# A change to a kernel

A Trainium2 kernel in raw Bass. Each change is traced through the code before it is run; then its result is given, and at the end why.

## The inputs

From the reference program:

~~~python
kernel_name = 'mk_gnn_resnorm_d4_gnn_r16_df1ee5'
~~~

The reference program's inputs, by name, type and shape:

~~~text
x: float32 [6250, 128]
src: int32 [106250]
dst: int32 [106250]
edge_attr_128: float32 [106250, 128]
edge_attr_3: float32 [106250, 3]
L0_gnn_W: float32 [128, 128]
L0_gnn_attn_l: float32 [128]
L0_gnn_attn_r: float32 [128]
L1_gnn_global_feat: float32 [1, 128]
L1_gnn_W_c: float32 [384, 128]
L1_gnn_b_c: float32 [128]
L1_gnn_W1: float32 [128, 128]
L1_gnn_b1: float32 [128]
L1_gnn_W2: float32 [128, 128]
L1_gnn_b2: float32 [128]
L1_gnn_W3: float32 [128, 128]
L1_gnn_b3: float32 [128]
L2_gnn_W1: float32 [128, 128]
L2_gnn_as1: float32 [128]
L2_gnn_ad1: float32 [128]
L2_gnn_We1: float32 [3, 128]
L2_gnn_ae1: float32 [128]
L2_gnn_b1: float32 [128]
L2_gnn_g1: float32 [128]
L2_gnn_be1: float32 [128]
L2_gnn_W2: float32 [128, 128]
L2_gnn_as2: float32 [128]
L2_gnn_ad2: float32 [128]
L2_gnn_We2: float32 [3, 128]
L2_gnn_ae2: float32 [128]
L2_gnn_b2: float32 [128]
L2_gnn_g2: float32 [128]
L2_gnn_be2: float32 [128]
L2_gnn_W3: float32 [128, 128]
L2_gnn_as3: float32 [128]
L2_gnn_ad3: float32 [128]
L2_gnn_We3: float32 [3, 128]
L2_gnn_ae3: float32 [128]
L2_gnn_b3: float32 [128]
L2_gnn_g3: float32 [128]
L2_gnn_be3: float32 [128]
L3_gnn_W1: float32 [5, 128, 128]
L3_gnn_b1: float32 [5, 128]
L3_gnn_W2: float32 [5, 128, 128]
L3_gnn_b2: float32 [5, 128]
L3_gnn_bn1_g: float32 [5, 128]
L3_gnn_bn1_b: float32 [5, 128]
L3_gnn_bn2_g: float32 [5, 128]
L3_gnn_bn2_b: float32 [5, 128]
L3_gnn_bn3_g: float32 [5, 128]
L3_gnn_bn3_b: float32 [5, 128]
~~~

## The kernel

This version passes the check below. Parts that the changes do not touch are left out, as marked.

~~~python
from contextlib import ExitStack
import concourse.bass as bass
from concourse import mybir
F32 = mybir.dt.float32
BF16 = mybir.dt.bfloat16
F16 = mybir.dt.float16
F32R = mybir.dt.float32r
I32 = mybir.dt.int32
ALU = mybir.AluOpType
ACT = mybir.ActivationFunctionType
AX = mybir.AxisListType
P = 128
N = 6250
E = 106250
D = 128
NB = -(-N // P)
GB = 5
NBP = -(-NB // (2 * GB)) * 2 * GB
NP = NBP * P
W = 4
TE = W * P
T = -(-E // TE)
TP = T + 1
U = 16
NG = 8
RT = 16
# ... lines 27 to 30 left out
K = -(-(T + NB - 1) // U) * U
KJ = -(-K // P)
KP = KJ * P
KW = KP * W
# ... lines 35 to 38 left out
PE_LAG, DVE_LAG, ACT_LAG = 7, 8, 6
# ... lines 40 to 43 left out
FIRST = 14
EARLY = 86
STORED = T // 2
RUN = 16
NV = -(-(W * T) // RUN)
NH = 3
PAIR = 2
C = D + 4
DEN, FS, MAX, ER = 0, 1, D + 1, D + 2
R = D + 1
RC = D + 2
# ... lines 55 to 61 left out
ET = W * T
DUMP = NB * P
BINS = NB + 1
HT = ET // 2
# ... lines 66 to 68 left out
RG = 4
# ... lines 70 to 74 left out
AT = -(-E // P)
# ... lines 76 to 87 left out
GS = 4
GROUPS = -(-NB // GS)
XE = 3
X0 = 2 * GROUPS - 2
assert X0 + -(-NB // XE) + 2 < NB
PAD_DST = NBP * P
L2VECS = ("b", "g", "be")
GVECS = ("b1", "b2", "bn1_g", "bn1_b", "bn2_g", "bn2_b", "bn3_g", "bn3_b")
def build(nc, a, out):
    ctx = ExitStack()
    with ctx:
        pe, dve, act, pool, sp = nc.tensor, nc.vector, nc.scalar, nc.gpsimd, nc.sync
        def sb(name, cols, dt=F32, parts=P):
# ... lines 101 to 107 stand in the diff
        mask_rows = dram("mask_rows", (KP + NG, P, TE), BF16)
        tail_rows = dram("tail_rows", (L1U * P, D))
        gat_rows = dram("gat_rows", (NP, RC))
        gathered = dram("gathered_0", (T // PAIR, P, PAIR * W * RC))
        sums_t = dram("sums_t", (P, NP))
        by_src = dram("by_src", (ET * P, RC))
        counts = dram("counts", ((NB + 1) * P * NWIN, WD), F16)
        adj = counts.rearrange("(i p w) c -> i p (w c)", p=P, w=NWIN)
        of_steps = dram("of_steps", (2, P, AK))
        step_rows = dram("step_rows", (2, AK), I32)
        joint = dram("joint", (1, 1))
        joint_at = dram("joint_at", (1, 1), I32)
        sorted_ids = dram("sorted_ids", (ET, 2 * P))
        X = sb("x_nodes", NBP * D)
        XTa = sb("xT_a", NP)
        XTb = sb("xT_b", NP)
        ident = sb("ident", P)
# ... lines 125 to 129 left out
        vec = sb("vectors", 128)
        aff = sb("affine", 2)
# ... lines 132 to 135 left out
        rows5 = [sb(f"rows5_{h}", GB * D) for h in range(2)]
        Wcur = sb("w_cur", D + 2)
# ... lines 138 to 140 left out
        er0 = sb("er_0", NBP)
# ... lines 142 to 145 left out
        S = gsb("state", NBP * C)
# ... lines 147 to 151 left out
        src_cols = gsb("src_cols", ET)
        dst_cols = gsb("dst_cols", ET)
        Wext = gsb("w_ext", 4 * (D + 2))
        src_idx = gsb("src_idx", ET, I32)
        extra = gsb("extra_counts", NV * NBP, F16)
        staging = gsb("gat_stage", 2 * GB * RC)
        gst = [staging[:, h * GB * RC:(h + 1) * GB * RC] for h in range(2)]
        al_cols = gsb("al_cols", 4 * KW + AHEAD * W)
        ring = gsb("ring", RT * W * RC)
# ... lines 161 to 172 left out
        PS = ctx.enter_context(nc.psum_tensor("ps", [P, 8 * 512], F32))
# ... lines 174 to 198 left out
        def end_phase(pool_dmas=()):
            for name, count in pool_dmas:
                pool.wait_ge(q[name], count)
            if pool_dmas:
                pool.dma_reset(sem_range)
            nc.all_engine_barrier(sems_to_clear=sem_range)
        def settled(eng):
            eng.sem_inc(q["open"], 1)
        class Serial:
            def __init__(self):
                self.counts = {"chain": 0, "load2": 0}
                self.last = ()
            def wait(self, eng):
                for name in self.last:
                    eng.wait_ge(q[name], self.counts[name])
            def together(self, *steps):
                for eng in {id(eng): eng for eng, *_ in steps}.values():
                    self.wait(eng)
                after = set()
                for eng, ins, *inc in steps:
                    name = "load2" if eng is pool and inc else "chain"
                    ins().then_inc(q[name], *(inc or [1]))
                    self.counts[name] += (inc or [1])[0]
                    after.add(name)
                self.last = tuple(sorted(after))
            def __call__(self, *step):
                self.together(step)
        def xb(t, c=D):
            return t[:, :].rearrange("p (b c) -> p b c", c=c)
        Xb, Sb = xb(X), xb(S, C)
        Sf = Sb[:, :, FS:FS + D]
        row = lambda v: v.rearrange("(a n) -> a n", a=1)
        col = lambda v: v.rearrange("(n a) -> n a", a=1)
        VB = {}
        def vcol(name):
            if name not in VB:
# ... lines 235 to 240 stand in the diff
                                           fill=1.0, base=0, pattern=[[-1, P]], channel_multiplier=1))
        s(pool, lambda: pool.iota(iota_p[:, :], pattern=[[0, 1]], base=0, channel_multiplier=1,
                                  allow_small_or_imprecise_dtypes=True))
# ... lines 244 to 283 stand in the diff
            load(Wst[:, i * D:(i + 1) * D], w)
        load(vcol("gf"), a["L1_gnn_global_feat"].rearrange("a n -> n a"))
        for v in ("b_c", "b1", "b2", "b3"):
            load(vcol("L1" + v), col(a["L1_gnn_" + v]))
        for l in range(3):
            for v in L2VECS:
                load(vcol(f"L2{v}{l}"), col(a[f"L2_gnn_{v}{l + 1}"]))
        g0 = len(VB)
        for l in range(GIN):
            for v in GVECS:
# ... lines 294 to 348 stand in the diff
        s(dve, lambda: dve.tensor_copy(XTb[0:1, 3072:3072 + T], firsts))
        s(dve, lambda: dve.tensor_tensor(start_row[:, 0:T], start_row[:, 0:T], XTb[0:1, 3072:3072 + T], ALU.add))
        s(dve, lambda: dve.memset(start_row[:, T:TP], float(T + NB - 1)))
# ... lines 352 to 375 stand in the diff
        s(dve, lambda: dve.tensor_copy(dlocB, dlocR))
# ... lines 377 to 395 stand in the diff
        s(dve, lambda: dve.tensor_scalar(tabR[:, 2 * KJ:3 * KJ], tcol, float(T - 1), 1.0, ALU.min, ALU.add))
        s(dve, lambda: dve.tensor_copy(tI, tcol))
        s(dve, lambda: dve.tensor_scalar(tI, tI, RT - 1, None, ALU.bitwise_and))
        s(dve, lambda: dve.tensor_copy(tabR[:, KJ:2 * KJ], tI))
        s(dve, lambda: dve.tensor_scalar(tabR[:, KJ:2 * KJ], tabR[:, KJ:2 * KJ], float(W * RC), None, ALU.mult))
        s(pe, lambda: pe.transpose(PS[0:3 * KJ, 0:P], tabR, ident[:, :]))
        s(dve, lambda: dve.tensor_copy(rows5[0][0:3 * KJ, 0:P].bitcast(I32), PS[0:3 * KJ, 0:P]))
        steptab = XTb[0:1, 0:3 * KP].bitcast(I32)
        s.together(*[(sp, lambda r=r, o=r * KP: sp.dma_start(
            steptab[:, o:o + KP].rearrange("a (j p) -> a j p", p=P),
            rows5[0][r * KJ:(r + 1) * KJ, 0:P].bitcast(I32)), 16) for r in range(3)])
        rowtab = lambda r, o, n=K: steptab[:, r * KP + o:r * KP + o + n]
        of_row = lambda t, c, i: t[:, :].rearrange("a (k c) -> a k c", c=c)[:, :, i]
        s.together((dve, lambda: dve.memset(act_tab[:, :], 0)), (dve, lambda: dve.memset(dve_tab[:, :], 0)),
                   (dve, lambda: dve.memset(pe_tab[:, :], 0)))
        s(dve, lambda: dve.memset(of_row(act_tab, 2, 1), T))
        s.together(*[(dve, lambda t=t, c=c, i=i, r=r, lead=lead: dve.tensor_copy(
            of_row(t, c, i)[:, PAD - lead:PAD - lead + K], rowtab(r, 0)))
            for t, c, wanted in ((act_tab, 2, ACT_ROWS), (dve_tab, 4, DVE_ROWS), (pe_tab, 1, PE_ROWS)) for i, (r, lead) in enumerate(wanted)])
        s(dve, lambda: dve.memset(change, 0.0))
# ... lines 416 to 423 stand in the diff
        for l in range(3):
            w0 = VB[f"We{l}0"]
            s(pe, lambda: pe.matmul(PS[:, 3 * l:3 * l + 3], vcol(f"ae{l}").to_broadcast([P, P]),
# ... lines 427 to 449 stand in the diff
            hits = [XTa[:, i * size:(i + 1) * size] for i in range(15)] + \
                [XTb[:, i * size:(i + 1) * size] for i in range(15)] + \
                [ring[:, i * size:(i + 1) * size] for i in range(20)]
            hit = [v.bitcast(BF16) for v in hits]
            assert len(hit) >= BINS
            block = al_cols[:, 0:HT].bitcast(BF16)
            strip = al_cols[:, 416:512].bitcast(BF16)
            earlier = al_cols[:, 512:576].bitcast(BF16)
            choose = al_cols[:, 576:608].bitcast(F16)
            below, lower = al_cols[:, 640:768], al_cols[:, 768:896]
            count, cum = S[:, ET:2 * ET], S[:, 5 * KW:5 * KW + ET]
            whole = count.bitcast(I32)
# ... lines 462 to 466 left out
            def constants():
# ... lines 468 to 473 left out
                s.wait(pe)
                s.wait(dve)
            def count_bins():
# ... lines 477 to 483 left out
                m.then_inc(q["product"], 1)
# ... lines 485 to 492 left out
            def bin_starts():
                dve.wait_ge(q["product"], 1)
# ... lines 495 to 505 left out
            def rank_bins():
                s.wait(pe)
                for b in range(BINS):
                    if b >= 4:
                        pe.wait_ge(q["summed"], b - 3)
                    for h in range(2):
                        to = PS[:, b % 4 * 1024 + h * 512:b % 4 * 1024 + h * 512 + HT]
# ... lines 513 to 532 left out
        def edge_scores(s):
            def to_cols(src, dst):
                s.together(*[(pe, lambda i=i: pe.transpose(PS[:, 2048 + i * P:2048 + (i + 1) * P],
                                                           src[:, i * P:(i + 1) * P], ident[:, :]))
                             for i in range(KJ * W)])
                s(dve, lambda: dve.tensor_copy(dst.rearrange("p (j k w) -> p j w k", j=KJ, w=W),
                                               PS[:, 2048:2048 + KW].rearrange("p (j w k) -> p j w k", j=KJ, w=W)))
# ... lines 540 to 549 left out
        def extra_counts(s):
# ... lines 551 to 569 left out
            def make(v):
                if v == 0:
                    s.wait(act)
                if v >= 8:
                    act.wait_ge(q["product"], v - 7)
# ... lines 575 to 579 left out
            for r in range(NV):
                for i in range(masks_before(r), masks_before(r + 1)):
                    make_masks(i)
                dve.wait_ge(q["product"], (r + 1) * RUN)
                dve.tensor_copy(extra[:, r * NBP:(r + 1) * NBP], PS[:, r % 4 * 512:r % 4 * 512 + NBP]
                                ).then_inc(q["evac"], 1)
            for v in range(ET):
# ... lines 587 to 590 left out
                pe.matmul(PS[:, r % 4 * 512:r % 4 * 512 + NBP], one[v % 8][:, 0:P], one[v % 8][:, P:size],
                          start=v % RUN == 0, stop=v % RUN == RUN - 1).then_inc(q["product"], 1)
# ... lines 593 to 595 left out
        def masks_before(r):
            groups = ET // L1U
            return 0 if r == 0 else min(NMADE, LATE - BEGIN + (r - 1) * RUN * (groups - LATE) // ET)
        def load_numbers(i):
            b = i % MADE
            if i >= MADE:
                sp.wait_ge(q[f"st{b}"], 16 * (i // MADE))
            sp.dma_start(made[b].rearrange("p (s e) -> p s e", e=TE),
                         dloc_rows[i * MS:(i + 1) * MS, :].rearrange("(a s) e -> a s e", a=1)
                         .to_broadcast([P, MS, TE])).then_inc(q[f"dl{b}"], 16)
# ... lines 606 to 609 left out
        def store_masks(i):
            b = i % MADE
            sp.wait_ge(q["m_ready"], i + 1)
            sp.dma_start(mask_rows[i * MS:(i + 1) * MS, :, :].rearrange("s p e -> p s e"),
                         made[b].rearrange("p (s e) -> p s e", e=TE)).then_inc(q[f"st{b}"], 16)
        def sort_rows():
# ... lines 616 to 622 left out
            for g in range(n):
# ... lines 624 to 628 left out
                src = rows_of[g * L1U * P:(g + 1) * L1U * P, :] if g < n - 1 else tail_rows
                for eng in (sp, act):
                    if g >= RG:
                        eng.wait_ge(q[f"rows{b}"], 16 * L1U * (g // RG))
                sp.dma_start(buf(b)[:, :, 0:D], tiled(src)).then_inc(q[f"ld{b}"], 16)
# ... lines 634 to 637 left out
                for o, t in ((D, src_cols), (D + 1, dst_cols)):
                    act.activation(buf(b)[:, :, o], t[:, g * L1U:(g + 1) * L1U], ACT.Copy).then_inc(q["stage"], 1)
# ... lines 640 to 643 left out
                pool.wait_ge(q["stage"], 2 * (g + 1))
# ... lines 645 to 650 left out
            for b in range(MADE):
                sp.wait_ge(q[f"st{b}"], 16 * len(range(b, NMADE, MADE)))
# ... lines 653 to 718 left out
        def adjacency_steps():
# ... lines 720 to 785 left out
            full = AT // P
# ... lines 787 to 812 left out
            s.wait(sp)
# ... lines 814 to 820 left out
        def turn():
            with pe.Fori(0, HALF) as it:
                for h in range(2):
                    pe.wait_ge(q["stage"], it * 2 + h + 1)
                    pe.wait_ge(q["evac"], it * 2 + h + 1)
                    for u in range(GB):
                        pe.transpose(PS[:, h * 1024 + u * D:h * 1024 + (u + 1) * D],
                                     rows5[h][:, u * D:(u + 1) * D], ident[:, :]).then_inc(q["mm"], 1)
        def node_to_feature(t, c, dst):
            src = group_src(t, c)
            pe.sem_inc(q["mm"], 2 * GB)
            dve.sem_inc(q["evac"], 2)
            with act.Fori(0, HALF) as it:
                for h in range(2):
                    act.wait_ge(q["mm"], it * (2 * GB) + (h + 1) * GB)
                    act.activation(rows5[h][:, :].rearrange("p (b c) -> p b c", c=D), src(it * 2 + h),
                                   ACT.Copy).then_inc(q["stage"], 1)
            turn()
            with dve.Fori(0, HALF) as it:
                for h in range(2):
                    dve.wait_ge(q["mm"], it * (2 * GB) + (h + 3) * GB)
                    dve.tensor_copy(dst[:, bass.ds((it * 2 + h) * (GB * P), GB * P)],
                                    PS[:, h * 1024:h * 1024 + GB * P]).then_inc(q["evac"], 1)
            end_phase()
        def feature_to_node(src, t, c, func, scale, shift):
            pe.sem_inc(q["mm"], 2 * GB)
            dve.sem_inc(q["evac"], 2)
            with act.Fori(0, HALF) as it:
                for h in range(2):
                    act.wait_ge(q["mm"], it * (2 * GB) + (h + 1) * GB)
                    act.activation(rows5[h][:, :], src[:, bass.ds((it * 2 + h) * (GB * P), GB * P)],
                                   func, bias=shift, scale=scale).then_inc(q["stage"], 1)
            turn()
            with dve.Fori(0, HALF) as it:
                for h in range(2):
                    dve.wait_ge(q["mm"], it * (2 * GB) + (h + 3) * GB)
# ... lines 857 to 860 left out
        def linear(src, w, dst, bias, func=None, scale=None, shift=None, second=None, norm=None):
            if func is not None:
                with act.Fori(0, NCH // 2) as it:
                    for h in range(2):
                        act.wait_ge(q["mm"], it * 2 + h + 1)
                        act.activation(rows5[h][:, 0:CH], src[:, bass.ds((it * 2 + h) * CH, CH)], func,
                                       bias=shift, scale=scale).then_inc(q["stage"], 1)
# ... lines 868 to 927 left out
        def conv_out(bias, gamma, beta):
# ... lines 929 to 936 left out
            def stage(it, h):
                dve.wait_ge(q["mm"], it * (2 * GB) + (h + 1) * GB)
                settled(dve)
                dve.tensor_tensor(rows5[h][:, :].rearrange("p (b c) -> p b c", c=D), group_src(S, C)(it * 2 + h),
                                  w[:, bass.ds((it * 2 + h) * GB, GB)].rearrange("p (b a) -> p b a", a=1)
                                  .to_broadcast([P, GB, D]), ALU.mult).then_inc(q["stage"], 1)
# ... lines 943 to 967 left out
        def layer_norm():
            st = XTa[:, 0:6 * NBP]
# ... lines 970 to 1013 left out
        def project(keep):
            if keep:
                dve.memset(Sb[:, :, DEN], 1.0).then_inc(q["memset"], 1)
            W2 = D + 2
# ... lines 1018 to 1022 left out
            def stage(g, h):
                act.wait_ge(q["mm"], g + 1)
                act.activation(rows5[h][:, :], XTa[:, bass.ds(g * (GB * P), GB * P)],
                               ACT.Identity, bias=aff[:, 1:2], scale=aff[:, 0:1]).then_inc(q["stage"], 1)
            def rows_out(it, h):
                act.wait_ge(q["mm"], it * 2 + h + 3)
                act.wait_ge(q[f"st{h}"], it * 16 + 16)
                for b0, n in ((0, 3), (3, GB - 3)):
                    v = PS[:, h * 1024 + b0 // 3 * 512:h * 1024 + b0 // 3 * 512 + n * W2]
                    act.activation(gst[h][:, b0 * RC:(b0 + n) * RC].rearrange("p (b c) -> p b c", c=RC)[:, :, 1:RC],
                                   v.rearrange("p (b c) -> p b c", c=W2)[:, :, 0:R], ACT.Copy
                                   ).then_inc(q["out"], 1)
# ... lines 1035 to 1053 left out
            with dve.Fori(0, HALF) as it:
                for h in range(2):
                    dve.wait_ge(q["out"], (it * 2 + h) * 2 + 6)
                    for b0, n in ((0, 3), (3, GB - 3)):
                        o = h * 1024 + b0 // 3 * 512
                        v = PS[:, o:o + n * W2].rearrange("p (b c) -> p b c", c=W2)
                        st = S[:, bass.ds((it * 2 + h) * (GB * C) + b0 * C, n * C)] \
                            .rearrange("p (b c) -> p b c", c=C)
                        if keep:
                            dve.tensor_copy(st[:, :, FS:FS + D], v[:, :, 0:D])
                            dve.tensor_scalar(st[:, :, MAX:MAX + 1], v[:, :, D:D + 1], cur[:, 3:4], None, ALU.add)
                            to = st[:, :, ER:ER + 1]
                        else:
                            to = er0[:, b0:][:, bass.ds((it * 2 + h) * GB, n)].rearrange("p (b a) -> p b a", a=1)
                        last = dve.tensor_copy(to, v[:, :, D + 1:D + 2])
# ... lines 1069 to 1082 left out
        def counts_of(eng, regs):
            to = count_regs[eng.engine][0:len(regs)]
# ... lines 1085 to 1127 left out
        def gather_first_layer(begin, end):
            first, pairs = begin // PAIR, (end - begin) // PAIR
# ... lines 1130 to 1144 left out
            def load(it, g):
                sp.dma_start(ring[:, g * W * RC:(g + 1) * W * RC],
                             gathered[bass.ds(it * (RT // PAIR // 2) + g // PAIR // 2, 1), :,
                                      g % PAIR * W * RC:(g % PAIR + 1) * W * RC].rearrange("a p c -> (a p) c")
                             ).then_inc(q[f"rows{g}"], 16)
# ... lines 1150 to 1190 left out
        NODE, COL, BLOCK = range(3, 6)
        LIMIT = {BC: (0, NB * C), SLOT: (0, (RT - 1) * W * RC), NEED: (1, T), NODE: (0, NB * P), COL: (0, ET - W),
                 BLOCK: (FS, NB * C + FS)}
        def pipeline(eng, body, lag, table, rows, every, first=None, U=U, K=K):
# ... lines 1195 to 1220 left out
        def gat_edges(al0, streamed=False, turn=None):
# ... lines 1222 to 1275 left out
            def store_counts(n, u, later):
                for x in range(STREAMS):
                    act.wait_ge(q["out"], n * STREAMS + x + 1)
                    act.dma_start(counts[bass.ds(store_at[later % 2 * STREAMS + x], P, step=NWIN), :],
                                  evicted[u % 2 * STREAMS + x]).then_inc(q[f"st{u % 2 * STREAMS + x}"], 16)
            def pe_body(n, u, have, look):
# ... lines 1282 to 1289 left out
                if have(7):
# ... lines 1291 to 1297 left out
                    m.then_inc(q["product"], 1)
# ... lines 1299 to 1317 left out
            def dve_body(n, u, have, look):
                m = sm[u % 8]
                if have(0):
# ... lines 1321 to 1325 left out
                    dve.tensor_tensor_reduce(out=m[:, 0:TE], in0=spread(u)[:, 0:TE],
                                             in1=mask[g], scale=1.0,
                                             scalar=m[:, TE + 1:TE + 2], op0=ALU.add, op1=ALU.min,
                                             accum_out=m[:, TE:TE + 1]).then_inc(q["masked"], 1)
                if have(8):
                    v = (u - 8) % U
                    st = S[:, bass.ds(look(BC, -DVE_LAG), R)]
                    dve.wait_ge(q["product"], n - 7)
# ... lines 1334 to 1354 left out
            def act_body(n, u, have, look):
# ... lines 1356 to 1367 left out
                if have(6):
                    v = (u - 6) % U
                    act.wait_ge(q["transposed"], n - 5)
                    if have(10):
                        act.wait_ge(q["product"], n - 9)
                    act.activation(pw[v % 4], bank(BP + v % 2, TE), ACT.Copy).then_inc(q["pw_ready"], 1)
# ... lines 1374 to 1396 left out
            if not streamed:
                for i in range(2 * STREAMS):
                    act.wait_ge(q[f"st{i}"], 16 * K // 2)
# ... lines 1400 to 1402 left out
        def source_sums():
            dve.memset(S[:, :], 0.0).then_inc(q["memset"], 1)
# ... lines 1405 to 1412 left out
            def load(g, h, done=None):
                if done is not None:
                    sp.wait_ge(q["product"], done)
                    sp.wait_ge(q["stage"], g * 2 - 6)
                sp.dma_start(ring[:, h * group:(h + 1) * group].rearrange("p (t c) -> p t c", c=RC),
                             by_src[bass.ds(g * (RG * TE), RG * TE), :].rearrange("(t p) c -> p t c", p=P)
                             ).then_inc(q[f"ld{h}"], 16)
            for h in range(RG):
                load(h, h)
            loads, pairs = T // RG, (EARLY - FIRST) // PAIR
# ... lines 1423 to 1431 left out
            with act.Fori(0, T // RT) as it:
                for h in range(RG):
                    act.wait_ge(q[f"ld{h}"], it * 16 + 16)
                    v = ring[:, h * group:(h + 1) * group].rearrange("p (t c) -> p t c", c=RC)
                    for o, to in ((D, src_cols), (D + 1, dst_cols)):
                        act.activation(to[:, bass.ds((it * RG + h) * (RG * W), RG * W)], v[:, :, o], ACT.Copy
                                       ).then_inc(q["stage"], 1)
            def pe_body(n, u, have, look):
# ... lines 1440 to 1445 left out
                m.then_inc(q["product"], 1)
            def dve_body(n, u, have, look):
                if have(0):
                    dve.wait_ge(q["stage"], look(NEED, 0))
                    if have(4):
                        dve.wait_ge(q["product"], n - 3)
# ... lines 1452 to 1456 left out
                if have(2):
                    v = (u - 2) % SU
                    st = S[:, bass.ds(look(BLOCK, -2), D)]
                    dve.wait_ge(q["product"], n - 1)
                    if have(3):
                        dve.wait_ge(q["summed"], n - 2)
                    dve.tensor_tensor(st, st, bank(v % 4, D), ALU.add).then_inc(q["summed"], 1)
# ... lines 1464 to 1467 left out
        def second_layer(l, following):
# ... lines 1469 to 1476 left out
            def rectify(w):
                if w >= 2:
                    act.wait_ge(q["mm"], w - 1)
                act.activation(rows5[w % 2][:, 0:width_of(w)], XTa[:, w * WD:w * WD + width_of(w)], ACT.Relu,
                               bias=aff[:, 1:2], scale=aff[:, 0:1]).then_inc(q["stage"], 1)
# ... lines 1482 to 1493 left out
            def pe_program():
                for w in range(NWIN):
                    pe.wait_ge(q["stage"], w + 1)
# ... lines 1497 to 1501 left out
            def dve_program():
                for w in range(NWIN):
                    dve.wait_ge(q["mm"], w + 1)
                    settled(dve)
                    dve.bn_stats(stat[:, w * 6:w * 6 + 6], bank(w % 4, min(WD, N - w * WD))).then_inc(q["stats"], 1)
# ... lines 1507 to 1514 left out
        def aggregate(l, first):
# ... lines 1516 to 1525 left out
            def sp_program():
                sp.dma_start(wst(7), a["L3_gnn_W2"][bass.ds(l, 1), :, :].rearrange("a i o -> (a i) o")
                             ).then_inc(q["load"], 16)
                for n in range(2 * NB):
                    k, i = divmod(n, NB)
                    before = n - len(part0) if k == 0 else n - len(part1) if i >= len(part1) else NB - 1
                    if n == NB:
                        sp.wait_ge(q["stage"], GROUPS)
# ... lines 1534 to 1536 left out
                    c0, c1 = edges[k]
                    sp.dma_start(tile_at(n), adj[i, :, c0:c1]).then_inc(q[sem_at(n)], 16)
                sp.wait_ge(q["load"], 16)
            def pieces(n, begin, end):
                k, i = divmod(n, NB)
                c0, c1 = edges[k]
# ... lines 1543 to 1546 left out
            def ready(eng, n):
                eng.wait_ge(q[sem_at(n)], 16 * use_at(n))
                if n >= 2:
                    eng.wait_ge(q["product"], n - 1)
            def dve_widen(n):
                k, i = divmod(n, NB)
                c0, c1 = edges[k]
# ... lines 1554 to 1563 left out
            def act_widen(n):
                k, i = divmod(n, NB)
                c0, c1 = edges[k]
# ... lines 1567 to 1571 left out
            def rectify(g):
# ... lines 1573 to 1575 left out
                act.activation(rows5[g % 2][:, 0:n], XTb[:, g * GS * P:g * GS * P + n], ACT.Copy if first else ACT.Relu,
                               **({} if first else dict(bias=aff[:, 1:2], scale=aff[:, 0:1]))).then_inc(q["stage"], 1)
# ... lines 1578 to 1580 left out
            def high(g):
                act.wait_ge(q["mm"], g + 1)
                act.activation(of(g, 0), space(g).rearrange("p (b c) -> p b c", c=D), ACT.Copy).then_inc(q["act_a"], 1)
# ... lines 1584 to 1648 left out
            def turn_group(g):
                pe.wait_ge(q["stage"], g + 1)
                if g >= 2:
                    pe.wait_ge(q["evac"], g - 1)
                for j in range(len(blocks_of(g))):
                    m = pe.matmul(space(g)[:, j * D:(j + 1) * D], rows5[g % 2][:, j * P:(j + 1) * P], wst(6),
                                  start=True, stop=True)
                m.then_inc(q["mm"], 1)
# ... lines 1657 to 1663 left out
            def product(n):
# ... lines 1665 to 1677 left out
                m.then_inc(q["product"], 1)
            def pe_program():
                turn_group(0)
                turn_group(1)
                for n in range(2 * NB):
# ... lines 1683 to 1686 left out
                        if n >= X0 and e < NB:
                            extra_sums(e)
                    if n == NB - 1:
                        s.wait(pe)
                    if n % NB == NB - 1:
                        for w in parts[n // NB]:
                            for x in range(3):
                                m = pe.matmul(bank_of(w), V3[0:NV, x * D:(x + 1) * D],
                                              run_hit[0:NV, w * WD:w * WD + width_of(w)], start=False, stop=x == 2)
                            m.then_inc(q["summed"], 1)
            sp_program()
            act_program()
            dve_program()
# ... lines 1700 to 1712 stand in the diff
        adjacency_steps()
        node_to_feature(S, C, XTb)
        s = Serial()
        s.together((sp, lambda: sp.dma_start(sums_t[:, :], XTb[:, :]), 16), (dve, lambda: dve.memset(S[:, :], 0.0)))
        s.together((dve, lambda: dve.memset(Sb[:, :, MAX], EMPTY)),
                   (dve, lambda: dve.tensor_copy(Sb[:, :, ER], er0[:, :])))
        s.wait(dve)
        end_phase()
        gat_edges(0, streamed=True)
        def divide_state():
            s = Serial()
            den = XTb[:, 0:NBP]
            s(dve, lambda: dve.tensor_scalar(den, Sb[:, :, DEN], 1e-9, None, ALU.max))
# ... lines 1726 to 1736 left out
        def softplus_layer(src, w, dst, bias, tmp):
# ... lines 1738 to 1741 left out
            with pe.Fori(0, NCH // 2) as it:
                for h in range(2):
                    pe.wait_ge(q["evac"], it * 2 + h + 1)
                    pe.matmul(bank(h, CH), w, chunk(src, it * 2 + h), start=True, stop=True).then_inc(q["mm"], 1)
            def read(i, h):
                dve.wait_ge(q["mm"], i + 3)
                dve.tensor_scalar(chunk(dst, i), bank(h, CH), bias, None, ALU.add).then_inc(q["evac"], 1)
            def minus_abs(i):
                dve.wait_ge(q["evac"], i + 3)
                dve.scalar_tensor_tensor(chunk(tmp, i), chunk(dst, i), -1.0, chunk(dst, i), ALU.mult, ALU.min
                                         ).then_inc(q["stage"], 1)
# ... lines 1753 to 1761 left out
            for i, v in enumerate(parts):
                act.wait_ge(q["stage"], (i + 1) * NCH // 4)
# ... lines 1764 to 1771 left out
        linear(XTa, wst(0), S, c1, second=(XTb, wst(1)))
# ... lines 1773 to 1800 left out
        s.wait(sp)
# ... lines 1802 to 1806 left out
        s.wait(sp)
# ... lines 1808 to 1834 left out
        s.wait(sp)
# ... lines 1836 to 1847 left out
        S = sb("last_state", NBP * C)
# ... lines 1849 to 1852 left out
        sp.dma_start(out[0:full * P, :].rearrange("(b p) f -> p b f", p=P), Xb[:, 0:full, :]).then_inc(q["out"], 16)
        sp.dma_start(out[full * P:N, :], Xb[0:N - full * P, full, :]).then_inc(q["out"], 16)
# ... lines 1855 to 1874 left out
~~~

## The check

Each version is built for the chip and then run in the instruction-level simulator with its race detector on. The run must end, and the outputs must be finite and agree with the reference within bounds. A version can fail by a data race, a semaphore race, a deadlock, NaN or inf, wrong values, a read of memory that it has not written, or a refusal by the build. The simulator fills memory that was never written with NaN and refuses most reads of bytes that still belong to an earlier tile. The race detector takes semaphore waits and drains, with what follows from them, as order. Queue order serves between TensorE's matmuls and transposes, except in the row-tile case below; on another engine it does not order a compute instruction's write after an earlier compute instruction's read, whatever the distance. It also counts as data races, when nothing orders them, two engines on one PSUM bank and 32-partition quadrant, reads included; two matmuls from different row tiles of one tiling mode into one bank and quadrant; and two Pool instructions in which different Q7 cores both read or both write the same 16 partitions, the cores being counted from each operand's start partition. A wait on an engine's compute instruction covers its earlier compute instructions. Most reads of SBUF or PSUM bytes last written under another tensor's name are refused, padding included.

## Change 1, to the kernel above

~~~diff
--- before.py
+++ after.py
@@ -101,7 +101,6 @@
             return ctx.enter_context(nc.sbuf_tensor(name, [parts, cols], dt))
         def dram(name, shape, dt=F32):
             return nc.dram_tensor(name, shape, dt).ap()
-        src_pad = dram("src_pad", (TP, TE), I32)
         dst_pad = dram("dst_pad", (TP, TE), I32)
         ea3_pad = dram("ea3_pad", (TP, TE * 3))
         dloc_rows = dram("dloc_rows", (KP + NG, TE), BF16)
@@ -235,6 +234,7 @@
                 VB[name] = len(VB)
             return vec[:, VB[name]:VB[name] + 1]
         s = Serial()
+        dve.memset(vec[:, :], 0.0).then_inc(q["memset"], 1)
         s(pool, lambda: pool.memset(ones[:, :], 1.0))
         s(pool, lambda: pool.memset(ident[:, :], 0.0))
         s(pool, lambda: pool.affine_select(out=ident[:, :], in_=ident[:, :], compare_op=ALU.not_equal,
@@ -244,40 +244,72 @@
         s(pool, lambda: pool.iota(iota_row[:, :], pattern=[[1, P]], base=0, channel_multiplier=0,
                                   allow_small_or_imprecise_dtypes=True))
         s(dve, lambda: dve.tensor_copy(ident_b[:, :], ident[:, :]))
-        s(dve, lambda: dve.memset(XTa[:, :], 0.0))
+        zero_rows = ring[:, RT * W * RC - D:RT * W * RC]
+        s(dve, lambda: dve.memset(zero_rows, 0.0))
+        s(dve, lambda: dve.memset(XTa[0:1, 0:3 * (TE * TP - E)], 0.0))
         s(dve, lambda: dve.memset(X[:, (NB - 1) * D:], 0.0))
-        s(dve, lambda: dve.memset(vec[:, :], 0.0))
+        s(dve, lambda: dve.memset(S[:, 0:KW].bitcast(I32), DUMP))
+        s(dve, lambda: dve.memset(S[:, 5 * KW:6 * KW].bitcast(I32), PAD_DST))
         s(dve, lambda: dve.memset(small[:, :], 0.0))
         for h in range(2):
             s(dve, lambda: dve.memset(gst[h], 1.0))
         pad_i = XTb[0:1, 0:TE * TP - E].bitcast(I32)
-        dump_i = XTb[0:1, 2048:2048 + TE * TP - E].bitcast(I32)
-        s(dve, lambda: dve.memset(dump_i, DUMP))
         s(dve, lambda: dve.memset(pad_i, PAD_DST))
         flat = lambda t: t.rearrange("t e -> (t e)")
-        zeros = XTa[:, 0:D]
-        loads = []
+        others = []
         def load(dst, src):
-            loads.append((dst, src))
+            others.append((dst, src))
         full = N // P
-        load(Xb[:, 0:full, :], a["x"][0:full * P, :].rearrange("(b p) f -> p b f", p=P))
-        load(Xb[0:N - full * P, full, :], a["x"][full * P:N, :])
-        for pad, name, fill in ((src_pad, "src", dump_i), (dst_pad, "dst", pad_i)):
-            load(flat(pad)[0:E].rearrange("(p c) -> p c", p=125), a[name].rearrange("(p c) -> p c", p=125))
-            load(row(flat(pad)[E:]), fill)
-        load(flat(ea3_pad)[0:3 * E].rearrange("(p c) -> p c", p=125),
-             a["edge_attr_3"].rearrange("(p c) k -> p (c k)", p=125))
-        n_pad = 3 * (TE * TP - E)
-        load(row(flat(ea3_pad)[3 * E:]), XTa[0:1, 0:n_pad])
+        W2 = D + 2
+        XC = NBP // GB
+        run_i = XTb[0:NV, 2047:2048].bitcast(I32)
+        firsts = XTb[0:1, 1024:1024 + T].bitcast(I32)
+        srcR = S[:, 0:KW].bitcast(I32)
+        dstT = S[:, 5 * KW:6 * KW].bitcast(I32)
+        whole_tiles = E // TE
+        score_cols = [vcol(f"{x}{l}") for l in range(4) for x in ("as", "ad")]
+        score_vecs = [a[n] for n in ("L0_gnn_attn_l", "L0_gnn_attn_r", *[f"L2_gnn_{x}{l}" for l in (1, 2, 3)
+                                                                         for x in ("as", "ad")])]
+        gat_w = [a["L0_gnn_W"]] + [a[f"L2_gnn_W{l}"] for l in (1, 2, 3)]
+        left = T * TE - E
+        with nc.allow_non_contiguous_dma(reason="vectors laid along partitions"):
+            sp.dma_start(firsts, row(a["dst"][0:1 + (T - 1) * TE:TE])).then_inc(q["ld0"], 16)
+            sp.dma_start(run_i, col(a["dst"][0:E:RUN * P])).then_inc(q["ld0"], 16)
+            sp.dma_start(flat(dst_pad)[0:E].rearrange("(p c) -> p c", p=125),
+                         a["dst"].rearrange("(p c) -> p c", p=125)).then_inc(q["ld1"], 16)
+            sp.dma_start(flat(ea3_pad)[0:3 * E].rearrange("(p c) -> p c", p=125),
+                         a["edge_attr_3"].rearrange("(p c) k -> p (c k)", p=125)).then_inc(q["ld1"], 16)
+            for l in range(4):
+                act.dma_start(Wext[:, l * W2:l * W2 + D], gat_w[l]).then_inc(q["ld3"], 16)
+            for to, v in zip(score_cols, score_vecs):
+                act.wait_ge(q["memset"], 1)
+                act.dma_start(to, col(v)).then_inc(q["ld3"], 16)
+            for g in range(NB // XC):
+                act.dma_start(Xb[:, g * XC:(g + 1) * XC, :],
+                              a["x"][g * XC * P:(g + 1) * XC * P, :].rearrange("(b p) f -> p b f", p=P)
+                              ).then_inc(q[f"got{g}"], 16)
+            act.dma_start(Xb[:, NB // XC * XC:full, :],
+                          a["x"][NB // XC * XC * P:full * P, :].rearrange("(b p) f -> p b f", p=P)
+                          ).then_inc(q[f"got{NB // XC}"], 16)
+            s.wait(act)
+            act.dma_start(Xb[0:N - full * P, full, :], a["x"][full * P:N, :]).then_inc(q[f"got{NB // XC}"], 16)
+            s.wait(sp)
+            sp.dma_start(row(flat(dst_pad)[E:]), pad_i).then_inc(q["ld1"], 16)
+            sp.dma_start(row(flat(ea3_pad)[3 * E:]), XTa[0:1, 0:3 * (TE * TP - E)]).then_inc(q["ld1"], 16)
+            for to, name in ((srcR, "src"), (dstT, "dst")):
+                sp.dma_start(to[:, 0:TE], a[name][0:P * TE].rearrange("(p e) -> p e", e=TE)).then_inc(q["ld2"], 16)
+                sp.dma_start(to[0:whole_tiles - P, TE:2 * TE],
+                             a[name][P * TE:whole_tiles * TE].rearrange("(p e) -> p e", e=TE)).then_inc(q["ld2"], 16)
+                sp.dma_start(to[whole_tiles - P:whole_tiles - P + 1, TE:TE + E - whole_tiles * TE],
+                             row(a[name][whole_tiles * TE:E])).then_inc(q["ld2"], 16)
+            ea_all = ring[0:125, 2 * GB * P:2 * GB * P + 3 * E // 125]
+            sp.dma_start(ea_all, a["edge_attr_3"].rearrange("(p c) k -> p (c k)", p=125)).then_inc(q["ld4"], 16)
         tail0 = (ET // L1U - 1) * L1U * P
         load(tail_rows[0:E - tail0, :], a["edge_attr_128"][tail0:E, :])
         left = L1U * P - (E - tail0)
         for r in range(0, left, P):
             n = min(P, left - r)
-            load(tail_rows[E - tail0 + r:E - tail0 + r + n, :], XTa[0:n, 0:D])
-        gat_w = [a["L0_gnn_W"]] + [a[f"L2_gnn_W{l}"] for l in (1, 2, 3)]
-        for l in range(4):
-            load(Wext[:, l * (D + 2):l * (D + 2) + D], gat_w[l])
+            load(tail_rows[E - tail0 + r:E - tail0 + r + n, :], zero_rows[0:n, :])
         l1w = [a["L1_gnn_W_c"][0:D, :], a["L1_gnn_W_c"][D:2 * D, :], a["L1_gnn_W_c"][2 * D:3 * D, :],
                a["L1_gnn_W1"], a["L1_gnn_W2"], a["L1_gnn_W3"]]
         for i, w in enumerate(l1w):
@@ -294,55 +326,122 @@
                 vcol(f"G{v}{l}")
         for i, v in enumerate(GVECS):
             load(vec[:, g0 + i:g0 + GIN * len(GVECS):len(GVECS)], a["L3_gnn_" + v].rearrange("l n -> n l"))
-        for l, (n1, n2) in enumerate([("L0_gnn_attn_l", "L0_gnn_attn_r")] +
-                                     [(f"L2_gnn_as{l}", f"L2_gnn_ad{l}") for l in (1, 2, 3)]):
-            load(vcol(f"as{l}"), col(a[n1]))
-            load(vcol(f"ad{l}"), col(a[n2]))
         for l in range(3):
             load(vcol(f"ae{l}"), col(a[f"L2_gnn_ae{l + 1}"]))
             w0 = len(VB)
             for c in range(3):
                 vcol(f"We{l}{c}")
             load(vec[:, w0:w0 + 3], a[f"L2_gnn_We{l + 1}"].rearrange("c n -> n c"))
-        for eng in (sp, act):
-            s.wait(eng)
         with nc.allow_non_contiguous_dma(reason="vectors laid along partitions"):
-            for i, (dst, src) in enumerate(loads):
-                (sp, act)[i % 2].dma_start(dst, src).then_inc(q["load"], 16)
-            run_i = XTb[0:NV, 2047:2048].bitcast(I32)
-            sp.dma_start(run_i, col(a["dst"][0:E:RUN * P])).then_inc(q["load"], 16)
-            firsts = XTb[0:1, 1024:1024 + T].bitcast(I32)
-            sp.dma_start(firsts, row(a["dst"][0:1 + (T - 1) * TE:TE])).then_inc(q["load"], 16)
-        for eng in (pe, dve, act, pool, sp):
-            eng.wait_ge(q["load"], 16 * (len(loads) + 2))
-        end_phase()
+            for dst, src in others:
+                sp.dma_start(dst, src).then_inc(q["load"], 16)
+        def project_first(s):
+            turned = [ring[:, h * GB * P:(h + 1) * GB * P] for h in range(2)]
+            n = NBP // GB
+            s.wait(pe)
+            s.wait(act)
+            def turn_group(g):
+                pe.wait_ge(q[f"got{min(g * GB // XC, NB // XC)}"], 32 if g * GB // XC == NB // XC else 16)
+                if g >= 1:
+                    pe.wait_ge(q["stage"], 2 * g)
+                for u in range(GB):
+                    m = pe.transpose(PS[:, 6 * 512 + u * P:6 * 512 + (u + 1) * P], Xb[:, g * GB + u, :], ident[:, :])
+                m.then_inc(q["transposed"], 1)
+            def multiply(g):
+                pe.wait_ge(q["stage"], 2 * g + 2)
+                if g >= 1:
+                    pe.wait_ge(q["out"], 4 * g)
+                for u in range(GB):
+                    o = 512 + u // 3 * 512 + u % 3 * W2
+                    m = pe.matmul(PS[:, o:o + W2], turned[g % 2][:, u * P:(u + 1) * P], Wext[:, 0:W2], start=True,
+                                  stop=True)
+                m.then_inc(q["product"], 1)
+            def stage(g):
+                act.wait_ge(q["transposed"], g + 1)
+                if g >= 2:
+                    act.wait_ge(q["product"], g - 1)
+                for c0, c1 in ((0, 512), (512, GB * P)):
+                    act.activation(turned[g % 2][:, c0:c1], PS[:, 6 * 512 + c0:6 * 512 + c1], ACT.Copy
+                                   ).then_inc(q["stage"], 1)
+            def rows_out(g):
+                act.wait_ge(q["product"], g + 1)
+                if g >= 2:
+                    act.wait_ge(q["st0"], 16 * (g - 1))
+                for b0, m in ((0, 3), (3, GB - 3)):
+                    v = PS[:, 512 + b0 // 3 * 512:512 + b0 // 3 * 512 + m * W2].rearrange("p (b c) -> p b c", c=W2)
+                    act.activation(gst[g % 2][:, b0 * RC:(b0 + m) * RC].rearrange("p (b c) -> p b c", c=RC)[:, :, 1:RC],
+                                   v[:, :, 0:R], ACT.Copy).then_inc(q["out"], 1)
+                    act.activation(er0[:, g * GB + b0:g * GB + b0 + m].rearrange("p (b a) -> p b a", a=1),
+                                   v[:, :, D + 1:W2], ACT.Copy).then_inc(q["out"], 1)
+            def store(g):
+                act.wait_ge(q["out"], 4 * g + 4)
+                act.dma_start(gat_rows[g * GB * P:(g + 1) * GB * P, :].rearrange("(b p) f -> p b f", p=P),
+                              gst[g % 2].rearrange("p (b c) -> p b c", c=RC)).then_inc(q["st0"], 16)
+            def groups(first, last):
+                for g in range(first, last):
+                    multiply(g)
+                    if g + 1 < n:
+                        turn_group(g + 1)
+            turn_group(0)
+            for g in range(n):
+                stage(g)
+                if g:
+                    rows_out(g - 1)
+                    store(g - 1)
+            rows_out(n - 1)
+            store(n - 1)
+            return groups
         start_row = XTb[0:1, 2048:2048 + TP]
         kcol = small[:, 0:KJ]
         tcol = small[:, 8:8 + KJ]
         bcol = small[:, 16:16 + KJ]
         b128 = small[:, 24:24 + KJ]
         tcol_i = step_idx[:, :]
-        srcR = S[:, 0:KW].bitcast(I32)
         dstR = S[:, KW:2 * KW].bitcast(I32)
         eaR = S[:, 2 * KW:5 * KW]
         tabR = small[:, 32:32 + 3 * KJ]
         tI = small[:, 48:48 + KJ].bitcast(I32)
-        ea_all = XTb[0:125, 3584:3584 + 3 * E // 125]
         dlocR = XTa[:, 0:KW]
         srcF = XTa[:, KW:2 * KW]
         alR = XTa[:, 2 * KW:3 * KW]
-        dstT = S[:, 5 * KW:6 * KW].bitcast(I32)
         dlocB = XTa[:, 3 * KW:4 * KW].bitcast(BF16)[:, 0:KW]
         BC, SLOT, NEED = range(3)
         PE_ROWS = [(SLOT, -PE_LAG)]
         DVE_ROWS = [(SLOT, AHEAD), (BC, 1), (BC, -DVE_LAG)]
         ACT_ROWS = [(BC, 0), (NEED, AHEAD)]
         change = XTb[0:1, 3072:3072 + KP]
-        s = Serial()
         s(pool, lambda: pool.iota(kcol, pattern=[[P, KJ]], base=0, channel_multiplier=1,
                                   allow_small_or_imprecise_dtypes=True))
         s(pool, lambda: pool.iota(start_row, pattern=[[1, TP]], base=0, channel_multiplier=0,
                                   allow_small_or_imprecise_dtypes=True))
+        def to_cols(src, dst):
+            s.together(*[(pe, lambda i=i: pe.transpose(PS[:, 2048 + i * P:2048 + (i + 1) * P],
+                                                       src[:, i * P:(i + 1) * P], ident[:, :]))
+                         for i in range(KJ * W)])
+            s(dve, lambda: dve.tensor_copy(dst.rearrange("p (j k w) -> p j w k", j=KJ, w=W),
+                                           PS[:, 2048:2048 + KW].rearrange("p (j w k) -> p j w k", j=KJ, w=W)))
+        pe.wait_ge(q["ld3"], 16 * 12)
+        s.together(*[(pe, lambda l=l: pe.transpose(PS[:, (12 + l) * D:(13 + l) * D], Wext[:, l * W2:l * W2 + D],
+                                                   ident[:, :])) for l in range(4)])
+        s(dve, lambda: dve.tensor_copy(rows5[0][:, 0:4 * D], PS[:, 12 * D:16 * D]))
+        s.together(*[(pe, lambda l=l, v0=VB[f"as{l}"]: pe.matmul(PS[:, 1536 + 2 * l:1536 + 2 * l + 2],
+                                                                 rows5[0][:, l * D:(l + 1) * D], vec[:, v0:v0 + 2],
+                                                                 start=True, stop=True)) for l in range(4)])
+        dve.wait_ge(q["ld3"], 16 * 12)
+        s(dve, lambda: dve.tensor_scalar(xb(Wext, W2)[:, :, D:W2], PS[:, 1536:1544].rearrange("p (l c) -> p l c", c=2),
+                                         -1.0, None, ALU.mult))
+        project_groups = project_first(s)
+        dve.wait_ge(q["ld2"], 96)
+        s(dve, lambda: dve.tensor_copy(srcF, srcR))
+        to_cols(srcF, alR)
+        project_groups(0, 1)
+        s.together((dve, lambda: dve.tensor_copy(src_cols[:, :], alR[:, 0:ET])),
+                   (dve, lambda: dve.tensor_copy(src_idx[:, :], alR[:, 0:ET])),
+                   (dve, lambda: dve.tensor_copy(dlocR, dstT)))
+        to_cols(dlocR, alR)
+        project_groups(1, 2)
+        s(dve, lambda: dve.tensor_copy(dst_cols[:, :], alR[:, 0:ET]))
+        dve.wait_ge(q["ld0"], 32)
         s(dve, lambda: dve.tensor_scalar(firsts, firsts, 7, None, ALU.logical_shift_right))
         s(dve, lambda: dve.memset(firsts[:, 0:1], 0))
         s(dve, lambda: dve.tensor_copy(run_dst[0:NV, :], run_i))
@@ -352,24 +451,19 @@
         for o in range(0, TP, 512):
             n = min(512, TP - o)
             s(pe, lambda: pe.matmul(PS[:, o:o + n], ones[0:1, :], start_row[:, o:o + n], start=True, stop=True))
+        project_groups(2, 8)
         s.together(*[(dve, lambda j=j: dve.tensor_scalar(XTb[:, 4096 + j * 512:4096 + j * 512 + TP], PS[:, 0:TP],
                                                          kcol[:, j:j + 1], 0.0, ALU.is_le, ALU.add,
                                                          accum_out=tcol[:, j:j + 1])) for j in range(KJ)])
         s(dve, lambda: dve.tensor_scalar(tcol, tcol, 1.0, None, ALU.subtract))
         s(dve, lambda: dve.tensor_tensor(bcol, kcol, tcol, ALU.subtract))
         s(dve, lambda: dve.tensor_scalar(b128, bcol, float(P), None, ALU.mult))
-        s.together((dve, lambda: dve.tensor_copy(tcol_i, tcol)), (dve, lambda: dve.memset(S[:, 0:KW], 0.0)),
-                   (dve, lambda: dve.memset(S[:, 5 * KW:6 * KW], 0.0)))
+        s(dve, lambda: dve.tensor_copy(tcol_i, tcol))
         def by_step(j, dst, tab, w):
             return pool, lambda: pool.indirect_dma_start(dst[:, j * w:(j + 1) * w], None, tab[:, :],
                                                          bass.IndirectOffsetOnAxis(tcol_i[:, j:j + 1], 0)), 16
-        def by_tile(j, to, pad):
-            n = min(P, T - j * P)
-            return sp, lambda: sp.dma_start(to[0:n, j * TE:(j + 1) * TE], pad[j * P:j * P + n, :]), 16
-        s.together(*[by_step(j, *x) for j in range(KJ) for x in ((dstR, dst_pad, TE), (eaR, ea3_pad, 3 * TE))],
-                   *[by_tile(j, *x) for j in range(-(-T // P)) for x in ((srcR, src_pad), (dstT, dst_pad))],
-                   (act, lambda: act.dma_start(ea_all, a["edge_attr_3"].rearrange("(p c) k -> p (c k)", p=125)), 16))
-        s(dve, lambda: dve.tensor_copy(srcF, srcR))
+        pool.wait_ge(q["ld1"], 64)
+        s.together(*[by_step(j, *x) for j in range(KJ) for x in ((dstR, dst_pad, TE), (eaR, ea3_pad, 3 * TE))])
         s(dve, lambda: dve.tensor_copy(dlocR, dstR))
         s.together(*[(dve, lambda j=j, v=dlocR[:, j * TE:(j + 1) * TE]: dve.tensor_scalar(
             v, v, b128[:, j:j + 1], None, ALU.subtract)) for j in range(KJ)])
@@ -377,19 +471,7 @@
         s.together((sp, lambda: sp.dma_start(dloc_rows[0:KP, :].rearrange("(j p) e -> p j e", p=P),
                                              dlocB.rearrange("p (j e) -> p j e", e=TE)), 16),
                    (sp, lambda: sp.dma_start(dloc_rows[KP:KP + NG, :], dlocB[0:NG, 0:TE]), 16))
-        def to_cols(src, dst):
-            s.together(*[(pe, lambda i=i: pe.transpose(PS[:, 2048 + i * P:2048 + (i + 1) * P],
-                                                       src[:, i * P:(i + 1) * P], ident[:, :]))
-                         for i in range(KJ * W)])
-            s(dve, lambda: dve.tensor_copy(dst.rearrange("p (j k w) -> p j w k", j=KJ, w=W),
-                                           PS[:, 2048:2048 + KW].rearrange("p (j w k) -> p j w k", j=KJ, w=W)))
-        to_cols(srcF, alR)
-        s(dve, lambda: dve.tensor_copy(src_cols[:, :], alR[:, 0:ET]))
-        s(dve, lambda: dve.tensor_copy(src_idx[:, :], alR[:, 0:ET]))
-        s(dve, lambda: dve.tensor_copy(dlocR, dstT))
-        to_cols(dlocR, alR)
-        s(dve, lambda: dve.tensor_copy(dst_cols[:, :], alR[:, 0:ET]))
-        again = XTa[:, 0:ET - RUN]
+        again = XTa[:, KW:KW + ET - RUN]
         s(dve, lambda: dve.tensor_tensor(again, alR[:, RUN:ET], alR[:, 0:ET - RUN], ALU.is_equal))
         s(dve, lambda: dve.scalar_tensor_tensor(dst_cols[:, RUN:], again, 0.25, dst_cols[:, RUN:], ALU.mult, ALU.add))
         s(dve, lambda: dve.tensor_scalar(tabR[:, 0:KJ], bcol, float(C), None, ALU.mult))
@@ -416,8 +498,11 @@
         s(dve, lambda: dve.tensor_tensor(change[:, 0:K - 1], rowtab(BC, 1, K - 1), rowtab(BC, 0, K - 1), ALU.subtract))
         s(dve, lambda: dve.tensor_scalar(change, change, MASKED / C, None, ALU.mult))
         s(pe, lambda: pe.matmul(PS[:, 0:KP], ones[0:1, :], change, start=True, stop=True))
+        project_groups(8, NBP // GB)
         s(dve, lambda: dve.tensor_copy(fresh[:, :], PS[:, 0:KP]))
         s(dve, lambda: dve.tensor_copy(freetab[:, :], start_row[:, TG:T + 1:TG]))
+        for eng in (pe, dve):
+            eng.wait_ge(q["load"], 16 * len(others))
         vl = small[:, 32:41]
         eam = small[:, 41:44]
         tmp3 = small[:, 48:51]
@@ -427,23 +512,19 @@
                                     vec[:, w0:w0 + 3], start=True, stop=True))
         s(dve, lambda: dve.tensor_scalar(vl, PS[:, 0:9], -1.0, None, ALU.mult))
         s(dve, lambda: dve.memset(al_cols[:, 4 * KW:], 0.0))
+        dve.wait_ge(q["ld4"], 16)
         s(dve, lambda: dve.tensor_reduce(tmp3[0:125, :], ea_all.rearrange("p (n c) -> p c n", c=3), AX.X, ALU.add))
         s(pe, lambda: pe.matmul(PS[:, 0:3], ones[0:125, :], tmp3[0:125, :], start=True, stop=True))
         s(dve, lambda: dve.tensor_scalar(eam, PS[:, 0:3], 1.0 / E, None, ALU.mult))
         for l in range(3):
             s(dve, lambda: dve.tensor_tensor(tmp3, eam, vl[:, 3 * l:3 * l + 3], ALU.mult))
             s(dve, lambda: dve.tensor_reduce(aloop[:, l:l + 1], tmp3, AX.X, ALU.add))
-        s.together(*[(pe, lambda l=l: pe.transpose(PS[:, l * D:(l + 1) * D], Wext[:, l * (D + 2):l * (D + 2) + D],
-                                                   ident[:, :])) for l in range(4)])
-        s(dve, lambda: dve.tensor_copy(rows5[0][:, 0:4 * D], PS[:, 0:4 * D]))
-        s.together(*[(pe, lambda l=l, v0=VB[f"as{l}"]: pe.matmul(PS[:, 2 * l:2 * l + 2], rows5[0][:, l * D:(l + 1) * D],
-                                                                 vec[:, v0:v0 + 2], start=True, stop=True))
-                     for l in range(4)])
-        s(dve, lambda: dve.tensor_scalar(xb(Wext, D + 2)[:, :, D:D + 2], PS[:, 0:8].rearrange("p (l c) -> p l c", c=2),
-                                         -1.0, None, ALU.mult))
         c1 = vcol("c1")
         s(pe, lambda: pe.matmul(PS[:, 0:1], Wst[:, 2 * D:3 * D], vcol("gf"), start=True, stop=True))
         s(dve, lambda: dve.tensor_tensor(c1, PS[:, 0:1], vcol("L1b_c"), ALU.add))
+        act.wait_ge(q["st0"], 16 * NBP // GB)
+        s(dve, lambda: dve.memset(aff[:, 0:1], 1.0))
+        s(dve, lambda: dve.memset(aff[:, 1:2], 0.0))
         end_phase([("load2", s.counts["load2"])])
         def positions():
             size = HT
@@ -1700,13 +1781,6 @@
             pe_program()
             norm_affine(gv["bn1_g"], gv["bn1_b"], NWIN, s)
             end_phase()
-        s = Serial()
-        s(dve, lambda: dve.memset(aff[:, 0:1], 1.0))
-        s(dve, lambda: dve.memset(aff[:, 1:2], 0.0))
-        s(dve, lambda: dve.tensor_copy(Wcur[:, :], Wext[:, 0:D + 2]))
-        end_phase()
-        node_to_feature(X, D, XTa)
-        project(False)
         positions()
         sort_rows()
         source_sums()
~~~

### Trace

1. The hunks in order. `src_pad` goes. `vec` is now memset first, incrementing `memset`. XTa's full memset shrinks to `XTa[0:1, 0:3 * (TE * TP - E)]`; `zero_rows` in `ring`, and DUMP/PAD_DST fills in S, are added. One `load` semaphore is split into `ld0`..`ld4`, `got0`..`got4` and `load`. The `end_phase()` after the loads goes. `project_first` adds matmuls in banks 1, 2, 6 and 7, copies through `turned` (ring) and `gst`, and stores on `st0`. `to_cols` and the weight folding move earlier. `again` moves to XTa[KW:]. `project(False)` and `node_to_feature(X, D, XTa)` go at the end.

2. Numbers. T=208, TP=209, TE=512, KJ=2, KW=1024, NB=49, NBP=50, ET=832, RC=130, ring 8320 columns. TE*TP-E = 107008-106250 = 758, so the pad for ea3 is 2274 columns. XC=10, NB//XC=4, W2=130, NBP//GB=10 groups.

3. Do the counts match? `ld0`: 2 DMAs, waited at 32. `ld1`: dst, ea3 and two pads = 64, waited by pool at 64. `ld2`: three DMAs for each of two names = 96, waited at 96. `ld3`: 4+8 = 12 DMAs, waited at 192. `ld4`: one. `load`: all of `others`, by pe and dve. `st0`: ten stores, 160 at the end. Each agrees. Whether `q` holds `ld4` and the `got` names is in lines left out.

4. X loads. `turn_group(g)` waits `got{g//2}`, with 32 for g=8,9. Blocks 40..47 come with one DMA and block 48's 106 rows with another issued after `s.wait(act)`, thus after the memset of X[48*D:]. Block 49 is read for g=9 and is zero by that memset, which `got4` at 32 follows. Closed by `s.wait(act)`.

5. `vec`: act waits `memset` at 1 before the score columns; sp's later loads follow `s.wait(sp)`, whose chain increment comes from a later DVE instruction and covers the earlier memset. Ordered.

6. Node tables. For `srcR`, tiles 0..127 go to partitions 0..127 at columns 0:512; tiles 128..206 to partitions 0..78 at 512:1024; the last 266 edges to partition 79. The rest holds DUMP, or PAD_DST for `dstT`. Both memsets precede the DMAs through `s.wait(sp)`, and all columns are written. The S regions 0:1024 and 5120:6144 do not meet `dstR` or `eaR` (1024:5120).

7. With the barrier gone, which sources of DMAs are overwritten too soon? The line
`sp.dma_start(row(flat(ea3_pad)[3 * E:]), XTa[0:1, 0:3 * (TE * TP - E)]).then_inc(q["ld1"], 16)`
reads partition 0 of XTa, columns 0:2274. The next writer of XTa is
`dve.wait_ge(q["ld2"], 96)` then `s(dve, lambda: dve.tensor_copy(srcF, srcR))`, with `srcF = XTa[:, KW:2 * KW]`, columns 1024:2048. Partition 0 overlaps wholly in 1024:2048. After it `to_cols(srcF, alR)` writes 2048:3072, overlapping 2048:2274, and `dlocR` writes 0:1024.

8. Does anything order the DMA's read before that DVE write? DVE has waited on `ld3`, the chain and `ld2`; `ld1` is waited only by `pool.wait_ge(q["ld1"], 64)`, after `project_groups(2, 8)` in program text, and no pool result reaches DVE earlier. The pool iotas carry chain increments but precede that wait. The DMA is issued before the `ld2` DMAs on SP, yet the Trainium skill's page on DMA says completion is not FIFO per issuing engine, and that only the full count says a DMA's data has landed. The `ld2` count therefore says nothing about the ea3 pad DMA. This is a write after an unordered read, on every schedule: a data race. Late reads would put source ids into the pad.

9. The dst pad: `pad_i` reads XTb[0:1, 0:758]. `start_row` is at 2048, `firsts` at 1024, XTb[3072:] and 4096: follow; `steptab` at 0 comes after the pool's indirect loads, so behind `ld1`. This one is ordered.

10. PSUM. Projection products sit at 512..902 and 1024..1284 (banks 1, 2), transposes at 3072..3712 (banks 6, 7), `to_cols` at 2048:3072 (banks 4, 5), folding at 1536:2048 (bank 3), everything else in bank 0. PE's `turn_group(g)` waits `stage` 2g and `multiply(g)` waits `out` 4g, so act's reads are finished first. No bank meets two engines.

11. Deadlock? For g=0: transposed 1, stage 2, product 1. PE then turns g=1 (stage 2), act does stage(1) reaching 4, rows_out(0) makes out 4, and multiply(1) goes through. g=5 needs stage 12 and out 20: stage(5) and rows_out(4) supply them. g=9 needs 20 and 36: stage(9) and rows_out(8). Act never waits on anything behind PE's later groups. It drains.

12. `st0` in `rows_out`: `act.wait_ge(q["st0"], 16 * (g - 1))`. At g=2 the stores issued are 0 and 1, both on `st0`, and the wait is 16. Nothing has waited for store 0 before store 1 is issued, so partial increments of store 1 can help reach 16 while store 0 still reads `gst[0]`, which rows_out(2) rewrites. At g=5, four needed of five issued; at g=9, eight of nine. The Trainium skill's page on DMA warns of exactly two in-flight DMAs sharing one semaphore. This is a second fault, a semaphore race, met after group 2.

13. Remaining new operands. `turned` is ring 0:1280, `ea_all` 1280:3830, `zero_rows` 8192:8320: disjoint. `gst` column 0 is 1.0 from the memset, ordered by project_first's `s.wait(act)`. `again` at XTa[1024:1840] replaces dead `srcF`. `aff` is set before `end_phase`. Wcur's old copy served the removed `project(False)`.

14. Weighing. The ea3 pad DMA against the `srcF` copy comes first in the program and rests on no timing: step 8 found no wait between them. The shared `st0` of step 12 follows at group 2. Both rely on DMA completion being unordered within a queue. The forecast is a data race on XTa, with the semaphore race ranked second.

Verdict before the run: it fails with a data race (chance of passing: 13 in 100).

### Result

The version failed with a semaphore race.

~~~text
SemaphoreRace: Activation (I-217) waits for semaphore $176 st0 >= 16, which can be met by Activation (I-199) (incremented it to 16) and also by Activation (I-210) (incremented it to 32): on hardware the wait may pass after either.
~~~

## Trying a fix

Step 12 found this fault. Activation I-217 is the wait in `rows_out(2)` for `st0 >= 16`; I-199 is `store(0)` and I-210 is `store(1)`, both in flight on `st0`. A repair needs one semaphore per `gst` half, at the final wait too.

~~~diff
--- before.py
+++ after.py
@@ -367,5 +367,5 @@
                 act.wait_ge(q["product"], g + 1)
                 if g >= 2:
-                    act.wait_ge(q["st0"], 16 * (g - 1))
+                    act.wait_ge(q[f"st{g % 2}"], 16 * (g // 2))
                 for b0, m in ((0, 3), (3, GB - 3)):
                     v = PS[:, 512 + b0 // 3 * 512:512 + b0 // 3 * 512 + m * W2].rearrange("p (b c) -> p b c", c=W2)
@@ -377,5 +377,5 @@
                 act.wait_ge(q["out"], 4 * g + 4)
                 act.dma_start(gat_rows[g * GB * P:(g + 1) * GB * P, :].rearrange("(b p) f -> p b f", p=P),
-                              gst[g % 2].rearrange("p (b c) -> p b c", c=RC)).then_inc(q["st0"], 16)
+                              gst[g % 2].rearrange("p (b c) -> p b c", c=RC)).then_inc(q[f"st{g % 2}"], 16)
             def groups(first, last):
                 for g in range(first, last):
@@ -523,5 +523,6 @@
         s(pe, lambda: pe.matmul(PS[:, 0:1], Wst[:, 2 * D:3 * D], vcol("gf"), start=True, stop=True))
         s(dve, lambda: dve.tensor_tensor(c1, PS[:, 0:1], vcol("L1b_c"), ALU.add))
-        act.wait_ge(q["st0"], 16 * NBP // GB)
+        for h in range(2):
+            act.wait_ge(q[f"st{h}"], 16 * (NBP // GB // 2))
         s(dve, lambda: dve.memset(aff[:, 0:1], 1.0))
         s(dve, lambda: dve.memset(aff[:, 1:2], 0.0))
~~~

Each semaphore now has one store in flight: `store(g)` follows the wait for `store(g - 2)`. Five stores bring each to 80, the final wait. `st1` likely exists, as `project` uses `st{h}`. The XTa overlap of step 8 could show next, but the 128-partition `ld2` copies follow the pad read on the same queue, and a later write there comes after an earlier read, so their count should cover it. Chance of passing: 82 in 100.

The patched version passed the check.

The run confirms that the reported race is gone and that no second fault stopped the check; the patched version was not run on a chip. The patch cures the fault: each `gst` half now waits for its own store, and the two halves' stores may still overlap, so nothing of the change is given up. That `st1` exists was a guess at left-out lines, which the pass bears out. The three hunks were tested only together. One semaphore per `gst` half is not the only repair, as "needs" suggests: waiting for each store to finish before issuing the next would also remove the race, but the stores could then no longer overlap.

## Why change 1 failed

The deciding rule is in the Trainium skill's page on DMA: when two DMAs in flight share a semaphore, a wait for only part of their joint count can pass too soon, since early engine completions of one fill the other's count. A wait for the joint count of all of them, such as the one for 96 on `ld2`, is safe. A fast engine can count twice while a slow one still reads `gst[0]`. A chip could therefore store overwritten rows, so the harm is real, though no chip run shows it. Before the change, `project(False)` waited on a separate `st{h}` for each half.

The trace in hindsight. Step 12 found the reported fault with correct counts, but step 14, resting on step 8, ranked above it an XTa race that does not exist.

Step 8 said of `ld1` and the `srcF` copy: "The `ld2` count therefore says nothing about the ea3 pad DMA." It took non-FIFO completion as covering reads too. The same DMA page says that within one queue of one SDMA engine, a later descriptor's completion guarantees that earlier ones have finished reading, though not writing. The pad DMA only reads XTa, SP issues it before the `ld2` DMAs, and the 128-partition `ld2` loads use all 16 engines; DVE waits for the full 96. So the write to XTa is ordered after the read. These lines stay in the patched version, whose pass agrees with this.

That rule does not save `st0`, because its wait can pass before every engine has finished even store 0.

To carry over. When several DMAs raise one semaphore, check at each wait for a DMA that the wait does not count. Its increment is safe if it is ordered after the wait, or after the increments that the wait counts; otherwise it races. Before calling a write after a DMA's read a race, check for a full-count wait on a later DMA of the same queue that covers the same engines.
